# Moving the degree chain, the chunk keys and the join into the tail of the message passes, with filler matmuls and reordered start-up work

A Trainium2 kernel in raw Bass, reviewed for correctness before it was run.

## The reference

~~~python
import numpy as np
import jax
import jax.numpy as jnp
def _softmax(x, axis=-1):
    return jax.nn.softmax(x, axis=axis)
def _gelu(x):
    return jax.nn.gelu(x, approximate=True)
def _silu(x):
    return jax.nn.silu(x)
def _sigmoid(x):
    return jax.nn.sigmoid(x)
def _layernorm(x, axis=-1, eps=1e-05):
    m = jnp.mean(x, axis=axis, keepdims=True)
    v = jnp.var(x, axis=axis, keepdims=True)
    return (x - m) / jnp.sqrt(v + eps)
def _scatter_add(tgt, idx, src, axis=0):
    return tgt.at[idx].add(src)
def _segment_sum(src, seg, n):
    return jax.ops.segment_sum(src, seg, n)
kernel_name = 'mk_gnn_resnorm_d2_gnn_r32_5f3256'
def setup_inputs(seed: int=0):
    np.random.seed(seed)
    _w = jnp.asarray
    def _rec_inputs():
        import jax
        import jax.numpy as jnp
        _gk = jax.random.key(seed)
        x = -0.0003713 + 1 * jax.random.normal(jax.random.fold_in(_gk, 1), (3125, 128), jnp.float32)
        _s = jax.random.randint(jax.random.fold_in(_gk, 2), (50000,), 0, 3125, jnp.int32)
        _d = jax.random.randint(jax.random.fold_in(_gk, 3), (50000,), 0, 3125, jnp.int32)
        _loop = jnp.arange(3125, dtype=jnp.int32)
        src = jnp.concatenate([_s, _d, _loop])
        dst = jnp.concatenate([_d, _s, _loop])
        _o = jnp.argsort(dst, stable=True)
        src = src[_o]
        dst = dst[_o]
        edge_attr_32 = 0.000312547 + 1.00004 * jax.random.normal(jax.random.fold_in(_gk, 11), (103125, 32), jnp.float32)
        edge_weight = jax.random.uniform(jax.random.fold_in(_gk, 13), (103125,), jnp.float32, 0.0, 1)
        return (x, src, dst, edge_attr_32, edge_weight)
    x, src, dst, edge_attr_32, edge_weight = _rec_inputs()
    def _L0_gnn_setup():
        import jax, jax.numpy as jnp
        import numpy as np
        N = 3125
        E = 15625
        C_IN = 128
        C_OUT = 128
        C_EDGE = 32
        MESSAGE_STEPS = 2
        def _xavier(key, fan_in, fan_out):
            limit = float(np.sqrt(6.0 / (fan_in + fan_out)))
            return jax.random.uniform(key, (fan_in, fan_out), jnp.float32, -limit, limit)
        key = jax.random.key(seed)
        k = jax.random.split(key, 6)
        x = jax.random.normal(k[0], (N, C_IN), jnp.float32)
        edge_index = jax.random.randint(k[1], (2, E), 0, N, jnp.int64)
        edge_attr = jax.random.normal(k[2], (E, C_EDGE), jnp.float32)
        We1 = _xavier(k[3], 2 * C_IN + C_EDGE, C_OUT)
        be1 = jnp.zeros((C_OUT,), jnp.float32)
        We2 = _xavier(k[4], C_OUT, C_OUT)
        be2 = jnp.zeros((C_OUT,), jnp.float32)
        bias = jnp.zeros((C_OUT,), jnp.float32)
        return {'x': x, 'edge_index': edge_index, 'edge_attr': edge_attr, 'We1': We1, 'be1': be1, 'We2': We2, 'be2': be2, 'bias': bias}
    _L0_gnn_all = _L0_gnn_setup()
    _L0_gnn_in = {k: v for k, v in _L0_gnn_all.items() if k in ('We1', 'be1', 'We2', 'be2', 'bias')}
    del _L0_gnn_all
    def _L1_gnn_setup():
        import jax, jax.numpy as jnp
        import numpy as np
        N_NODES = 3125
        N_EDGES = 100000
        D = 128
        def gcn_conv(x, weight, bias, edge_index, edge_weight):
            n = x.shape[0]
            src, dst = (edge_index[0], edge_index[1])
            loop = jnp.arange(n, dtype=src.dtype)
            src = jnp.concatenate([src, loop])
            dst = jnp.concatenate([dst, loop])
            ew = jnp.concatenate([edge_weight, jnp.ones((n,), dtype=edge_weight.dtype)])
            deg = jax.ops.segment_sum(ew, dst, num_segments=n)
            dinv = jnp.where(deg > 0, jax.lax.rsqrt(jnp.where(deg > 0, deg, 1.0)), 0.0)
            norm = dinv[src] * ew * dinv[dst]
            h = x @ weight.T
            msg = h[src] * norm[:, None]
            out = jax.ops.segment_sum(msg, dst, num_segments=n)
            return out + bias
        key = jax.random.key(seed)
        k1, k2, k3, k4, k5 = jax.random.split(key, 5)
        x = jax.random.normal(k1, (N_NODES, D), dtype=jnp.float32)
        weight = jax.random.normal(k2, (D, D), dtype=jnp.float32) * (1.0 / np.sqrt(D))
        bias = jax.random.normal(k3, (D,), dtype=jnp.float32) * 0.01
        edge_weight = jax.random.uniform(k4, (N_EDGES,), dtype=jnp.float32)
        edge_index = jax.random.randint(k5, (2, N_EDGES), 0, N_NODES, dtype=jnp.int64 if jax.config.jax_enable_x64 else jnp.int32)
        return {'x': x, 'weight': weight, 'bias': bias, 'edge_weight': edge_weight, 'edge_index': edge_index}
    _L1_gnn_all = _L1_gnn_setup()
    _L1_gnn_in = {k: v for k, v in _L1_gnn_all.items() if k in ('weight', 'bias')}
    del _L1_gnn_all
    return {'x': x, 'src': src, 'dst': dst, 'edge_attr_32': edge_attr_32, 'edge_weight': edge_weight, 'L0_gnn_We1': _L0_gnn_in['We1'], 'L0_gnn_be1': _L0_gnn_in['be1'], 'L0_gnn_We2': _L0_gnn_in['We2'], 'L0_gnn_be2': _L0_gnn_in['be2'], 'L0_gnn_bias': _L0_gnn_in['bias'], 'L1_gnn_weight': _L1_gnn_in['weight'], 'L1_gnn_bias': _L1_gnn_in['bias']}
def reference(x, src, dst, edge_attr_32, edge_weight, L0_gnn_We1, L0_gnn_be1, L0_gnn_We2, L0_gnn_be2, L0_gnn_bias, L1_gnn_weight, L1_gnn_bias):
    import jax
    import jax.numpy as jnp
    def _L0_gnn_ref(x, edge_index, edge_attr, We1, be1, We2, be2, bias):
        import jax, jax.numpy as jnp
        import numpy as np
        N = 3125
        E = 15625
        C_IN = 128
        C_OUT = 128
        C_EDGE = 32
        MESSAGE_STEPS = 2
        def _xavier(key, fan_in, fan_out):
            limit = float(np.sqrt(6.0 / (fan_in + fan_out)))
            return jax.random.uniform(key, (fan_in, fan_out), jnp.float32, -limit, limit)
        ei = edge_index[0]
        ej = edge_index[1]
        h = x
        for _ in range(MESSAGE_STEPS):
            h_i = h[ei]
            h_j = h[ej]
            edge_input = jnp.concatenate([h_i, h_j, edge_attr], axis=-1)
            m_ij = jax.nn.relu(edge_input @ We1 + be1) @ We2 + be2
            m = jax.ops.segment_sum(m_ij, ej, num_segments=N)
            h = h + m
        return h + bias
    def _L1_gnn_ref(x, weight, bias, edge_weight, edge_index):
        import jax, jax.numpy as jnp
        import numpy as np
        N_NODES = 3125
        N_EDGES = 100000
        D = 128
        def gcn_conv(x, weight, bias, edge_index, edge_weight):
            n = x.shape[0]
            src, dst = (edge_index[0], edge_index[1])
            loop = jnp.arange(n, dtype=src.dtype)
            src = jnp.concatenate([src, loop])
            dst = jnp.concatenate([dst, loop])
            ew = jnp.concatenate([edge_weight, jnp.ones((n,), dtype=edge_weight.dtype)])
            deg = jax.ops.segment_sum(ew, dst, num_segments=n)
            dinv = jnp.where(deg > 0, jax.lax.rsqrt(jnp.where(deg > 0, deg, 1.0)), 0.0)
            norm = dinv[src] * ew * dinv[dst]
            h = x @ weight.T
            msg = h[src] * norm[:, None]
            out = jax.ops.segment_sum(msg, dst, num_segments=n)
            return out + bias
        h = gcn_conv(x, weight, bias, edge_index, edge_weight)
        h = jax.nn.relu(h)
        h = h + x
        return h
    edge_index = jnp.stack([src, dst])
    x = _layernorm(x + _L0_gnn_ref(x, edge_index, edge_attr_32, L0_gnn_We1, L0_gnn_be1, L0_gnn_We2, L0_gnn_be2, L0_gnn_bias), axis=-1)
    x = _layernorm(x + _L1_gnn_ref(x, L1_gnn_weight, L1_gnn_bias, edge_weight, edge_index), axis=-1)
    return x
_drawn_inputs = setup_inputs
def setup_inputs(seed=0):
    import zlib
    import numpy as np
    out = dict(_drawn_inputs(seed))
    spreads = {'L0_gnn_be1': (0.0, 0.1), 'L0_gnn_be2': (0.0, 0.1), 'L0_gnn_bias': (0.0, 2.0)}
    factors = {'edge_weight': 21.334, 'L1_gnn_bias': 8.0}
    for name, (base, spread) in spreads.items():
        noise = np.random.default_rng([zlib.crc32(name.encode()), seed]).standard_normal(out[name].shape)
        drawn = base * np.exp(spread * noise) if base else spread * noise
        out[name] = jnp.asarray(drawn.astype(out[name].dtype))
    for name, factor in factors.items():
        out[name] = (out[name] * factor).astype(out[name].dtype)
    return out
~~~

## The kernel before

This version passed the check below.

Parts that the change does not touch are left out, as marked.

~~~python
import concourse.bass as bass
from concourse import mybir
from contextlib import ExitStack
P = 128
NODES = 3125
EDGES = 103125
CE = 32
TILES = 26
NPAD = TILES * P
CH = 8
HALF = CH // 2
GE = CH * P
NG = -(-EDGES // GE)
PAIRS = (NG - 1) // 2
W = 64
CW = 8
HI = -(-NODES // P)
MID = HI * P // 2
BATCHES = (NG - 5) // 4
OWN_AT = CH - 1
PARTS4 = [(0, 6), (6, 6), (12, 6), (18, 7)]
KEYS = HI * CW
NWIN = -(-NODES // W)
OFF = 8191
BLK = 2 * P
NBLK = NPAD // BLK
EPS = 1e-5
TURN = "EPPEPEP" * 2
SIZE = {"E": 2, "P": 1}
def groups_in(items):
    return sum(SIZE[kind] for kind in items)
TG = groups_in(TURN)
TURNS = NG // TG
E_TURN, P_TURN = TURN.count("E"), TURN.count("P")
E_LAST = E_TURN * TURNS
P_LAST = P_TURN * TURNS
E_LAG, P_LAG = 3, 2
QUADS = [(q, min(4, TILES - q)) for q in range(0, TILES, 4)]
PIECES = [(t, min(7, TILES - t)) for t in range(0, TILES, 7)]
OUT_ACT = [t for t in range(1, 20, 2)]
OUT_DVE = [t for t in range(TILES) if t not in OUT_ACT]
OUTS = [(0, 1), (1, 1), (2, 2)] + QUADS[1:]
FULL = NODES // P
REST = NODES - FULL * P
def build(nc, xT, src_g, src_em, src_row, dst_row, dst_em, w_em, eaT, We1, be1, We2, be2, bias0, W1T, bias1,
          out, p_dram, q_dram, z_dram, base_dram, span_dram, cbase_dram):
    f32, bf16, f16, i32 = mybir.dt.float32, mybir.dt.bfloat16, mybir.dt.float16, mybir.dt.int32
    ALU, ACT, AX = mybir.AluOpType, mybir.ActivationFunctionType, mybir.AxisListType
    ctx = ExitStack()
    with ctx:
        def sb(name, shape, dt=f32):
            return ctx.enter_context(nc.sbuf_tensor(name, shape, dt))
        def sem(name):
            return ctx.enter_context(nc.semaphore(name))
# ... lines 55 to 157 left out
        ps = ctx.enter_context(nc.psum_tensor("ps", [P, 8, 512], f32))
        def hot_bf(s):
            return hot[s][:, :, 1, :].bitcast(bf16)[:, :, 0:W]
        def ps_pre(s, h):
            return ps[:, 2 * s + h, :]
        def ps_agg(s):
            return ps[:, 4 + s, 0:W]
        def ps_cw(s):
            return ps[0:4, 4 + s, W:2 * W]
        ps_own = ps[:, 6, :]
        ps_ids = ps[:, 7, :].bitcast(f16)[:, 0:4 * P]
        const_in = sem("const_in")
        meta_in = sem("meta_in")
        grp_in = sem("grp_in")
        x_in = [sem(f"x_in{i}") for i in range(len(PIECES))]
        xs_in = sem("xs_in")
        wpq_in = sem("wpq_in")
        be1_in = sem("be1_in")
        base_out = sem("base_out")
        base_in = sem("base_in")
# ... lines 178 to 278 left out
        USES = [PAIRS + 1, PAIRS]
        TAILS = [3 * USES[0] + 2, 3 * USES[1] + 2]
# ... lines 281 to 328 left out
        LAST_USE = 2 * (PAIRS + 1) + P_LAST // 2 + 1
# ... lines 330 to 509 left out
        def _(pe):
# ... lines 511 to 531 left out
            for p in range(3):
                if p < 2:
                    for a, copied, done in ((0, p_copied, p_mm), (1, q_copied, q_mm)):
                        for j in range(TILES // 2):
# ... lines 536 to 541 left out
                            for t in (2 * j, 2 * j + 1):
                                if a == 0 and p == 0 and t % PIECES[0][1] == 0:
                                    pe.wait_ge(x_in[t // PIECES[0][1]], 16)
                                mm = nc.tensor.matmul(ps[:, 4 * a + j % 4, (t % 2) * P:(t % 2 + 1) * P],
                                                      hT[:, t * P:(t + 1) * P], wpq[:, a, :], start=True, stop=True)
                            mm.then_inc(done, 1)
                    pe.wait_ge(p_copied, 13 * (p + 1))
                    pe.wait_ge(q_copied, 13 * (p + 1))
                if p == 0:
                    pe.wait_ge(flag_ready, 1)
                    fast = pe.value_load(flag[0:1, 0:1], min_val=0, max_val=1)
                    pe.wait_ge(const_in, 16 * 5)
                    pe.wait_ge(pool_const, 10)
                    pe.wait_ge(dve_const, 8)
                    for s in range(2):
                        pe.wait_ge(rhs_const[s], 16)
                if p == 1:
                    for t in range(TILES):
                        mm = nc.tensor.matmul(ps[:, 7, t:t + 1], cw[:, t * P:(t + 1) * P], parts[:, 0:1],
                                              start=True, stop=True)
                    mm.then_inc(deg_mm, 1)
                with pe.If(fast == 1):
                    def turn_ids(q):
                        for i in range(4):
                            col = own_ids[:, bass.ds(q * 4 + 3 + i, 1)].to_broadcast([P, P])
                            tr = nc.tensor.transpose(ps_ids[:, i * P:(i + 1) * P], col, ident16[:, :])
                        tr.then_inc(ids_turned, 1)
                    def own_part(j, q):
# ... lines 570 to 573 left out
                        if j == 0:
                            if not (p == 0 and type(q) is int and q == 0):
                                pe.wait_ge(own_copied, batch(p, q))
                            if type(q) is int and q == 0:
                                pe.wait_ge(part_left, 2 * len(QUADS) * (p + 1))
                                pe.wait_ge(part_cut, 2 * len(QUADS) * (p + 1))
                        t0, n = PARTS4[j]
                        for t in range(t0, t0 + n):
                            for k in range(3):
                                mm = nc.tensor.matmul(ps_own, p_part[k][:, t, :],
                                                      shot[j % 2][:, t - t0, :, :].rearrange("p j e -> p (j e)"),
                                                      start=(t == 0 and k == 0), stop=(t == HI - 1 and k == 2))
                        mm.then_inc(own_mm, 1)
                    def products(g, s, k, j, q):
                        n = nth(p, g)
                        pe.wait_ge(oht_made, n + 1)
                        pe.wait_ge(ea_in[s], 16 * used(p, s, k))
                        pe.wait_ge(qw_in[s], 16 * used(p, s, k))
                        for h in range(2):
                            if again(p, g):
                                pe.wait_ge(pre_added, 2 * (n - 2) + h + 1)
                            last = pre_products(s, h, own=is_own(g))
                            if h == 1 and is_own(g):
                                pe.wait_ge(own_copied, batch(p, q))
                                last = nc.tensor.matmul(ps_pre(s, 1)[:, (OWN_AT % HALF) * P:], own_rows[:, j, :],
                                                        ident[:, :], start=False, stop=True)
# ... lines 600 to 611 left out
                        pe.wait_ge(relu_done, 2 * n + 2)
                        sum_products(p, s, HALF, CH).then_inc(scat_mm, 1)
                    def step(g, s, k, j, q):
                        if q is not None:
                            own_part(j, q)
                        if type(g) is not int:
                            products(g + 1, 1 - s, k + s, (j + 1) % 4, q + 1 if j == 3 else q)
                        elif g < NG - 1:
                            products(g + 1, 1 - s, k + s, (g + 2) % 4, (g + 2) // 4)
                        sums(g, s)
                    def adjacency(q, m, first):
                        n = q * 2 + m
                        for b in range(CH // 2):
                            if b % 2 == 0:
                                pe.wait_ge(ehot_made, 2 * n + b // 2 + 1)
                            if not (first and m == 0):
                                pe.wait_ge(adj_copied, (n - 1) * (CH // 2) + b + 1)
                            for c in (2 * b, 2 * b + 1):
                                mm = nc.tensor.matmul(ps[:, b, (c % 2) * KEYS:(c % 2 + 1) * KEYS],
                                                      low[m][:, c, :], khot[m][:, c, :], start=True, stop=True)
                            mm.then_inc(adj_mm, 1)
                    def block_sums(q, slot, first):
                        pe.wait_ge(adj_copied, (q + 1) * CH)
                        if not first:
                            pe.wait_ge(part_copied, q)
                        for t in range(HI):
                            mm = nc.tensor.matmul(ps[:, 6, 0:P], blocks[slot][:, t, :], node_b[:, t, :],
                                                  start=(t == 0), stop=(t == HI - 1))
                        mm.then_inc(part_mm, 1)
                    def merge_sums(q, slot, added):
                        pe.wait_ge(part_copied, q + 1)
# ... lines 643 to 647 left out
                    def scatter3(m, slot, i, at, added):
                        for h in range(2):
                            pe.wait_ge(rows_in[slot][h], rows_of3(h, i, at) if at is not None else
                                       rows_before3(slot, h) + 16 * HALF * (P_LAST // 2 + 1))
                        pe.wait_ge(photw_made, m + 1)
# ... lines 653 to 661 left out
                        adjacency(n, 0, start and r == 0)
                        if not (start and r < 2):
                            merge_sums(n - 2, (r + 1) % 3, None if start and r == 2 else adds(i, at))
                        if not (start and r < 1):
                            block_sums(n - 1, (r + 1) % 2, start and r == 1)
                        adjacency(n, 1, False)
                    if p < 2:
                        if p == 0:
                            pe.wait_ge(ids_kept, 2)
                        else:
                            pe.wait_ge(dchain, 1)
                        turn_ids(0)
                        products(0, 0, 1, 1, 0)
                        own_part(0, 0)
                        groups(pe, step)
                    else:
                        turns(pe, step3)
                        done = TG * TURNS - 2 * E_LAG - P_LAG
                        merge_sums(E_LAST - 2, (E_LAST - 2) % 3, done + 2)
                        block_sums(E_LAST - 1, 1, False)
                        merge_sums(E_LAST - 1, (E_LAST - 1) % 3, done + 6)
                        scatter3(P_LAST, 0, None, None, done + 3)
                with pe.Else():
                    with pe.Fori(0, NG) as g:
                        n = nth(p, g)
                        if p < 2:
                            pe.wait_ge(g_lhs, n + 1)
                            pe.wait_ge(g_ea, 16 * (n + 1))
                            pe.wait_ge(g_qw, 16 * (n + 1))
                            for h in range(2):
                                last = pre_products(0, h)
                            last.then_inc(g_pre, 1)
                            pe.wait_ge(g_relu, n + 1)
# ... lines 695 to 700 left out
                def counted(b):
                    if b >= 4:
                        pe.wait_ge(cb_added, b - 3)
                    nc.tensor.matmul(ps[:, b % 4, 0:BLK], be2_row[:, :], cw[:, b * BLK:(b + 1) * BLK],
                                     start=True, stop=True).then_inc(cb_mm, 1)
                def updated(b):
                    nc.tensor.matmul(ps[:, 4 + b % 4, 0:BLK], we2[:, :], aggT[:, b * BLK:(b + 1) * BLK],
                                     start=True, stop=True).then_inc(m_mm, 1)
                if p == 0:
                    pe.wait_ge(agg_clear, 1)
# ... lines 711 to 715 left out
                if p == 1:
                    pe.wait_ge(agg_clear, 3)
                    pe.wait_ge(dchain, 1)
                    for b in range(NBLK + 2):
                        if b < NBLK:
# ... lines 721 to 746 left out
            for q, (t0, n) in enumerate(QUADS):
                if q >= 4:
                    pe.wait_ge(y_scaled, QUADS[q - 4][0] + QUADS[q - 4][1])
                for t in range(t0, t0 + n):
                    mm = nc.tensor.matmul(ps[:, q % 4, (t - t0) * P:(t - t0 + 1) * P],
                                          aggT[:, t * P:(t + 1) * P], w1t[:, :], start=True, stop=True)
                mm.then_inc(y_mm, 1)
        @block.scalar
        def _(act):
# ... lines 756 to 762 left out
            for p in range(3):
                if p < 2:
# ... lines 765 to 776 left out
                    if p == 0:
                        act.wait_ge(flag_ready, 1)
                        fast = act.value_load(flag[0:1, 0:1], min_val=0, max_val=1)
                    if p == 0:
                        act.wait_ge(meta_in, 48)
                        for k in range(3):
                            if k:
                                act.wait_ge(w_split, 2 * k)
                            split_weight(k)
                    else:
                        act.wait_ge(dchain, 3)
                        nc.scalar.activation(dtmp[:, :], dtmp[:, :], ACT.Sqrt).then_inc(ln_std, 1)
                    with act.If(fast == 1):
                        def one_hots(g, s, k):
                            n = nth(p, g)
                            act.wait_ge(dbc_in[s], 16 * used(p, s, k))
                            if again(p, g):
                                act.wait_ge(pre_mm, 2 * (n - 1))
                            nc.scalar.activation(lhs[s][0:W, :], dbc[s][:, :], ACT.Abs,
# ... lines 796 to 799 left out
                        def relu(g, s, k, j, q):
                            if type(g) is not int or g < NG - 1:
                                one_hots(g + 1, 1 - s, k + s)
                            if j == 3 and q is not None:
                                act.wait_ge(own_mm, batch(p, q) * 4 + 4)
                                nc.scalar.copy(own_rows[:, :, :], ps_own.rearrange("p (j e) -> p j e", e=P)
                                               ).then_inc(own_copied, 1)
                            n = nth(p, g)
                            added = gathered(g)
                            act.wait_ge(pre_added, 2 * n + 1)
                            m = msg[s][:, 0:HALF, :]
                            nc.scalar.activation(m, m, ACT.Relu).then_inc(relu_done, 1)
                            act.wait_ge(pre_added, 2 * n + 2)
                            if added < CH:
                                nc.scalar.activation(msg[s][:, added, :], ps_pre(s, 1)[:, (added % HALF) * P:], ACT.Relu)
                            m = msg[s][:, HALF:added, :]
                            nc.scalar.activation(m, m, ACT.Relu).then_inc(relu_done, 1)
                        for q, (t0, n) in enumerate(QUADS):
                            n = min(n, HI - t0)
                            nc.scalar.copy(p_part[0][:, t0:t0 + n, :], node_a[:, t0:t0 + n, :]).then_inc(part_cut, 1)
                        for q, (t0, n) in enumerate(QUADS):
                            n = min(n, HI - t0)
                            act.wait_ge(part_left, 2 * len(QUADS) * p + q + 1)
                            nc.scalar.copy(p_part[1][:, t0:t0 + n, :], rest[:, t0:t0 + n, :]).then_inc(part_cut, 1)
                        act.wait_ge(rel_ready, 2)
                        one_hots(0, 0, 1)
                        groups(act, relu)
                    with act.Else():
                        with act.Fori(0, NG) as g:
                            act.wait_ge(g_add, 2 * nth(p, g) + 2)
                            nc.scalar.activation(msg[0][:, :, :], msg[0][:, :, :], ACT.Relu).then_inc(g_relu, 1)
                if p == 1:
                    act.wait_ge(p_out, 2 * 16 * len(QUADS))
                    for q, (t0, n) in enumerate(QUADS):
                        act.wait_ge(u_tr, q + 1)
                        nc.scalar.copy(node_a[:, t0:t0 + n, :],
                                       ps[:, q % 4, 0:n * P].rearrange("p (t f) -> p t f", f=P)).then_inc(u_copied, 1)
                    act.wait_ge(ln_var, TILES)
                    nc.scalar.activation(std[:, :], mv[:, :, 1], ACT.Sqrt, bias=eps[:, 0:1]).then_inc(ln_std, 1)
# ... lines 839 to 843 left out
                    for q, (t0, n) in enumerate(QUADS):
                        act.wait_ge(z_tr, q + 1)
                        nc.scalar.copy(aggT[:, t0 * P:(t0 + n) * P], ps[:, q % 4, 0:n * P]).then_inc(z_copied, 1)
            def twice_x():
                act.wait_ge(ln_scale, 4)
# ... lines 849 to 851 left out
            with act.If(fast == 1):
                def copy_block(q, m, slot, first):
                    if not first:
                        act.wait_ge(part_mm, q - 1)
                    for b in range(CH // 2):
                        act.wait_ge(adj_mm, (q * 2 + m) * (CH // 2) + b + 1)
                        k = (m * CH + 2 * b) * CW
                        nc.scalar.copy(blocks[slot][:, :, k:k + 2 * CW].rearrange("p t (c j) -> p c t j", c=2),
                                       ps[:, b, 0:2 * KEYS].rearrange("p (c t j) -> p c t j", c=2, t=HI)
                                       ).then_inc(adj_copied, 1)
                def copy_sums(q, first):
                    act.wait_ge(part_mm, q + 1)
                    if not first:
                        act.wait_ge(merge_mm, q)
                    nc.scalar.copy(part[:, :], ps[:, 6, 0:P]).then_inc(part_copied, 1)
                def step3(i, at, g, n):
                    r = TURN[:at].count(TURN[at])
# ... lines 869 to 901 left out
        def _(dve):
            V = nc.vector
            V.memset(hT[:, NODES:NPAD], 0.0).then_inc(dve_const, 1)
            V.memset(be2_row[:, :], 0.0).then_inc(dve_const, 1)
            V.memset(parts[:, :], 1.0).then_inc(dve_const, 1)
            dve.wait_ge(dve_const, 3)
            V.memset(parts[0:1, :], 0.0).then_inc(dve_const, 1)
            V.memset(ones[:, :], 1.0).then_inc(dve_const, 1)
            V.memset(eps[:, :], EPS).then_inc(dve_const, 1)
            for s in range(2):
# ... lines 912 to 914 left out
            dve.wait_ge(grp_in, 16)
            V.tensor_reduce(cmin[:, :], dgrp, AX.X, ALU.min).then_inc(bounds, 1)
            V.scalar_tensor_tensor(dreal, dgrp, float(NODES), dgrp, ALU.is_lt, ALU.mult
                                   ).then_inc(bounds, 1)
            dve.wait_ge(bounds, 2)
            V.tensor_reduce(cmax[:, :], dreal, AX.X, ALU.max).then_inc(bounds, 1)
            V.tensor_reduce(bmin[:, :], cmin[:, :], AX.X, ALU.min).then_inc(bounds, 1)
            V.tensor_copy(cint[:, :], cmin[:, :]).then_inc(bounds, 1)
            dve.wait_ge(bounds, 5)
            V.tensor_reduce(bmax[:, :], cmax[:, :], AX.X, ALU.max).then_inc(bounds, 1)
            V.tensor_tensor(cspan[:, :], cmax[:, :], cmin[:, :], ALU.subtract).then_inc(bounds, 1)
            V.tensor_copy(bint[:, :], bmin[:, :]).then_inc(bounds, 1)
            dve.wait_ge(bounds, 8)
            V.tensor_tensor(spans[:, 0:1], bmax[:, :], bmin[:, :], ALU.subtract).then_inc(bounds, 1)
            V.tensor_reduce(spans[:, 1:2], cspan[:, :], AX.X, ALU.max).then_inc(bounds, 1)
            def flags():
                dve.wait_ge(base_in, 64)
                V.tensor_reduce(span_max[:, :], span_row[:, :].rearrange("a (n k) -> a k n", k=2), AX.X, ALU.max
                                ).then_inc(bounds, 1)
                dve.wait_ge(bounds, 11)
                V.tensor_single_scalar(fits[:, 0:1], span_max[:, 0:1], float(W), ALU.is_lt).then_inc(bounds, 1)
                V.tensor_single_scalar(fits[:, 1:2], span_max[:, 1:2], float(CW), ALU.is_lt).then_inc(bounds, 1)
                dve.wait_ge(bounds, 13)
                V.tensor_tensor(flag[:, :], fits[:, 0:1], fits[:, 1:2], ALU.mult).then_inc(flag_ready, 1)
            def chunk_keys():
                V.tensor_single_scalar(src_hi, srcs, 7, ALU.arith_shift_right).then_inc(chunk_ready, 1)
                V.tensor_single_scalar(srcs, srcs, P - 1, ALU.bitwise_and).then_inc(chunk_ready, 1)
                V.tensor_tensor(key[:, :], dsts[:, :], cbase, ALU.subtract).then_inc(chunk_ready, 1)
                V.tensor_scalar(lane_hi[:, :], lane[:, :], CH * CW - 1, CW.bit_length() - 1, ALU.bitwise_and,
                                ALU.arith_shift_right).then_inc(chunk_ready, 1)
                V.tensor_single_scalar(lane_lo[:, :], lane[:, :], CW - 1, ALU.bitwise_and).then_inc(chunk_ready, 1)
                dve.wait_ge(chunk_ready, 5)
                V.tensor_copy(lo[:, :], srcs).then_inc(chunk_ready, 1)
                V.scalar_tensor_tensor(key[:, :], src_hi, float(CW), key[:, :], ALU.mult, ALU.add
                                       ).then_inc(chunk_ready, 1)
                V.tensor_copy(lane_hif[:, :], lane_hi[:, :]).then_inc(chunk_ready, 1)
                V.tensor_copy(lane_lof[:, :], lane_lo[:, :]).then_inc(chunk_ready, 1)
                dve.wait_ge(chunk_ready, 9)
                V.tensor_scalar(mine[:, :], iota_row[:, 0:CH], lane_hif[:, 0:1], None, ALU.is_equal
                                ).then_inc(chunk_ready, 1)
                dve.wait_ge(chunk_ready, 10)
                V.tensor_tensor(picked.rearrange("r (g c) -> r g c", c=CH), cbase.rearrange("r (g c) -> r g c", c=CH),
                                mine[:, :].unsqueeze(1).to_broadcast([P, NG, CH]), ALU.mult).then_inc(chunk_ready, 1)
                dve.wait_ge(chunk_ready, 11)
                V.tensor_reduce(mcol[:, :], picked.rearrange("r (g c) -> r g c", c=CH), AX.X, ALU.add
                                ).then_inc(chunk_ready, 1)
                dve.wait_ge(chunk_ready, 12)
# ... lines 962 to 970 left out
            def weigh(s, g):
                return V.tensor_tensor(hot[s][:, :, 1, :], hot[s][:, :, 0, :],
                                       ws[:, bass.ds(g * CH, CH)].unsqueeze(2).to_broadcast([P, CH, W]), ALU.mult)
            def join():
                dve.wait_ge(m_added, NBLK)
                dve.wait_ge(cb_added, NBLK)
                V.scalar_tensor_tensor(xTs[:, :], hT[:, :], bias0_col[:, 0:1], xTs[:, :], ALU.add, ALU.add
                                       ).then_inc(x_joined, 1)
                dve.wait_ge(ln_std, 1)
                V.reciprocal(dtmp[:, :], dtmp[:, :]).then_inc(dchain, 1)
                dve.wait_ge(dchain, 4)
                V.tensor_tensor(dinv[:, :], dtmp[:, :], dmask[:, :], ALU.mult).then_inc(dchain, 1)
            def fast_steps(eng, scatter_hots, table_parts, vector_step, add_window, p):
                scatter_hots(0, 0)
# ... lines 985 to 998 left out
            for p in range(3):
                if p < 2:
# ... lines 1001 to 1008 left out
                    if p == 0:
# ... lines 1010 to 1013 left out
                        V.tensor_scalar(base_p[:, :], base_bc[:, :], iota_col[:, 0:1], None, ALU.add
                                        ).then_inc(rel_ready, 1)
                        dve.wait_ge(meta_in, 48)
                        V.tensor_tensor(drel[:, :].rearrange("p (g c) -> p g c", c=CH),
                                        dsts[:, :].rearrange("p (g c) -> p g c", c=CH),
                                        base_bc[:, :].unsqueeze(2).to_broadcast([P, NG, CH]), ALU.subtract
                                        ).then_inc(rel_ready, 1)
                    if p == 0:
                        V.tensor_scalar(own_ids[:, :].unsqueeze(2),
                                        srcs.rearrange("r (g c) -> r g c", c=CH)[:, :, OWN_AT:], float(MID), None,
                                        ALU.subtract).then_inc(ids_kept, 1)
                        V.tensor_copy(ident16[:, :], ident[:, :]).then_inc(ids_kept, 1)
                        weight_left(0)
                        weight_left(1)
                        dve.wait_ge(w_kept, 3)
                        dve.wait_ge(rel_ready, 2)
                        dve.wait_ge(dve_const, 8)
                        dve.wait_ge(const_in, 16 * 5)
                    else:
                        dve.wait_ge(deg_mm, 1)
                        V.tensor_scalar_add(deg[:, :], ps[:, 7, 0:TILES], 1.0).then_inc(dchain, 1)
                        dve.wait_ge(dchain, 1)
                        V.tensor_single_scalar(dmask[:, :], deg[:, :], 0.0, ALU.is_gt).then_inc(dchain, 1)
                        dve.wait_ge(dchain, 2)
                        V.tensor_copy(dtmp[:, :], ones[:, 0:1].to_broadcast([P, TILES])).then_inc(bounds, 1)
                        dve.wait_ge(bounds, 14)
                        V.copy_predicated(dtmp[:, :], dmask[:, :].bitcast(mybir.dt.uint32), deg[:, :]
                                          ).then_inc(dchain, 1)
                        dve.wait_ge(agg_clear, 2)
                with dve.If(fast == 1):
                    def add_window(g, s):
                        n = nth(p, g)
                        dve.sem_inc(passed, 1)
                        b = dve.value_load(base_row[0:1, bass.ds(g, 1)], min_val=0, max_val=NODES - 1)
                        dve.wait_ge(scat_mm, n + 1)
                        if p == 0:
                            c = cw[:, bass.ds(b, W)]
                            V.tensor_tensor(c, c, ps_cw(s), ALU.add)
                        a = aggT[:, bass.ds(b, W)]
# ... lines 1053 to 1061 left out
                    def table_parts():
# ... lines 1063 to 1069 left out
                        for q, (t0, n) in enumerate(QUADS):
                            n = min(n, HI - t0)
                            dve.wait_ge(part_cut, base + len(QUADS) + q + 1)
                            V.tensor_tensor(p_part[2][:, t0:t0 + n, :], rest[:, t0:t0 + n, :],
                                            p_part[1][:, t0:t0 + n, :], ALU.subtract).then_inc(part_left, 1)
                        dve.wait_ge(part_left, base + 2 * len(QUADS))
                        dve.wait_ge(p_out, 16 * len(QUADS) * (p + 1))
                        own_hots(0, 0)
                        own_hots(1, 0)
                    def own_hots(j, q):
                        done = batch(p, q) * 4 + j
                        if j == 0:
                            dve.wait_ge(ids_turned, batch(p, q) + 1)
                        if not (p == 0 and type(q) is int and q == 0 and j < 2):
                            dve.wait_ge(own_mm, done - 1)
                        t0, n = PARTS4[j]
                        for t in range(t0, t0 + n):
                            last = V.tensor_scalar(shot[j % 2][:, t - t0, :, :].rearrange("p j e -> p (j e)"), ps_ids,
                                                   row_id[:, t:t + 1], None, ALU.is_equal)
                        last.then_inc(shot_made, 1)
                    def vector_step(g, s, k, j, q):
                        n = nth(p, g)
                        more = type(g) is not int or g < NG - 1
                        if q is not None and j < 3:
                            own_hots(j + 1, q)
                        elif q is not None and not (type(q) is int and q == BATCHES - 1):
                            own_hots(0, q + 1)
                        if again(p, g):
                            dve.wait_ge(scat_mm, n - 1)
                        for h in range(2):
                            dve.wait_ge(rows_in[s][h], rows_of(p, s, h, g, k))
                            dve.wait_ge(pre_mm, 2 * n + h + 1)
                            c0, c1 = h * HALF, min((h + 1) * HALF, gathered(g))
                            V.tensor_tensor(msg[s][:, c0:c1, :],
                                            ps_pre(s, h)[:, 0:(c1 - c0) * P].rearrange("p (c f) -> p c f", f=P),
                                            gat[s][:, c0:c1, :], ALU.add).then_inc(pre_added, 1)
                        if type(g) is not int or g > 0:
                            if again(p, g):
                                dve.wait_ge(agg_added, n - 1)
                            add_window(g - 1, 1 - s)
                        if more:
                            scatter_hots(g + 1, 1 - s)
                        if type(g) is int and g == 1:
                            (chunk_keys if p == 0 else join)()
                    def add_sums(kind, g, n, bank, before):
                        if before is None:
                            dve.wait_ge(z_copied, len(QUADS))
                        for m in range(SIZE[kind]):
                            dve.sem_inc(passed, 1)
                            b = dve.value_load(base_row[0:1, bass.ds(g + m, 1)], min_val=0, max_val=NODES - 1)
                            dve.wait_ge(merge_mm if kind == "E" else pscat_mm, n + 1)
                            if before is not None or m > 0:
                                dve.wait_ge(sums_added, m if before is None else before + m)
                            a = aggT[:, bass.ds(b, W)]
                            V.tensor_tensor(a, a, ps[:, bank, m * W:(m + 1) * W], ALU.add).then_inc(sums_added, 1)
                    def e_hots(g, q, m, first):
                        if not first:
                            dve.wait_ge(adj_mm, ((q - 1) * 2 + m + 1) * (CH // 2))
                        for c in range(CH):
# ... lines 1129 to 1132 left out
                            if c % HALF == HALF - 1:
                                last.then_inc(ehot_made, 1)
                    def e_windows(g, q, slot, first):
                        if not first:
                            dve.wait_ge(merge_mm, q - 2)
# ... lines 1138 to 1143 left out
                        last.then_inc(mrg_made, 1)
                    def p_hots(g, m, slot, first):
                        if not first:
                            dve.wait_ge(pscat_mm, m - 1)
# ... lines 1148 to 1184 left out
                        dve.wait_ge(sums_added, done)
                    if p < 2:
                        fast_steps(dve, scatter_hots, table_parts, vector_step, add_window, p)
                    V.memset(scratch[:, :], 0.0).then_inc(agg_clear, 1)
                with dve.Else():
                    if p == 2:
                        dve.wait_ge(z_copied, len(QUADS))
                        twice_x()
                    if p == 1:
                        join()
                    if p == 0:
                        chunk_keys()
                        V.memset(lhs[0][0:W, :], 0.0).then_inc(g_group, 1)
                    with dve.Fori(0, NG) as g:
                        n = nth(p, g)
                        dve.wait_ge(g_group, n + 1)
                        if p < 2:
                            V.tensor_single_scalar(idxd[:, :], dsts[:, bass.ds(g * CH, CH)], float(NPAD - 1),
                                                   ALU.min).then_inc(g_idxd, 1)
                            V.memset(iota_win[:, :], 0.0).then_inc(g_lhs, 1)
                            dve.wait_ge(g_rows, 16 * CH * (n + 1))
# ... lines 1206 to 1231 left out
                if p == 0:
                    dve.wait_ge(xs_in, 16)
                    dve.wait_ge(chunk_ready, 14)
                    for b in range(NBLK):
                        cols = slice(b * BLK, (b + 1) * BLK)
                        dve.wait_ge(cb_mm, b + 1)
                        V.tensor_tensor(xTs[:, cols], ps[:, b % 4, 0:BLK], xTs[:, cols], ALU.add).then_inc(cb_added, 1)
                        dve.wait_ge(m_mm, b + 1)
                        dve.wait_ge(cb_added, b + 1)
                        V.tensor_tensor(hT[:, cols], ps[:, 4 + b % 4, 0:BLK], xTs[:, cols], ALU.add
                                        ).then_inc(m_added, 1)
                if p == 1:
# ... lines 1244 to 1262 left out
                    dve.wait_ge(ln_rstd, 1)
                    dve.wait_ge(dchain, 5)
                    dve.wait_ge(ln_var, TILES)
                    V.tensor_tensor(zscale[:, :], rstd[:, :], dinv[:, :], ALU.mult).then_inc(ln_scale, 1)
# ... lines 1267 to 1280 left out
            for q, (t0, n) in enumerate(QUADS):
                y = node_a[:, t0:t0 + n, :]
                dve.wait_ge(y_scaled, t0 + n)
                V.tensor_tensor(y, y, bias1_bc[:, :].unsqueeze(1).to_broadcast([P, n, P]), ALU.add).then_inc(y_made, 1)
                dve.wait_ge(y_made, 2 * q + 1)
                V.scalar_tensor_tensor(y, y, 0.0, x1[:, t0:t0 + n, :], ALU.max, ALU.add).then_inc(y_made, 1)
# ... lines 1287 to 1301 left out
def kernel(**inputs):
# ... lines 1303 to 1324 left out
    args = {n: nc.dram_tensor(n, a.shape, mybir.dt.from_np(a.dtype), kind="ExternalInput").ap()
            for n, a in arrays.items()}
    out = nc.dram_tensor("out", (NODES, P), f32, kind="ExternalOutput").ap()
    scratch = {n: nc.dram_tensor(n, (NPAD, P), f32, kind="Internal").ap() for n in ("p_dram", "q_dram", "z_dram")}
    build(nc, out=out, base_dram=nc.dram_tensor("base_dram", (NG,), i32, kind="Internal").ap(),
          cbase_dram=nc.dram_tensor("cbase_dram", (NG * CH,), i32, kind="Internal").ap(),
          span_dram=nc.dram_tensor("span_dram", (2 * NG,), f32, kind="Internal").ap(), **scratch, **args)
# ... lines 1332 to 1334 left out
~~~

## The change

The change takes work off the start of the two message passes. The 26 degree matmuls, their vector and scalar follow-ups, the join and the chunk keys move from the head of a pass to its last peeled groups, where the engines have slack. The degree result goes to unused columns of PSUM bank 4, so the id transposes in bank 7 need not wait for it. In the last groups, extra matmuls into the idle own-row bank keep the PE clock high, and the first one-hots of pass 1 and the first vector step are reordered to start sooner.

~~~diff
--- before.py
+++ after.py
@@ -17,8 +17,9 @@
 HI = -(-NODES // P)
 MID = HI * P // 2
 BATCHES = (NG - 5) // 4
 OWN_AT = CH - 1
+DEG_AT = 4 * BATCHES - 3
 PARTS4 = [(0, 6), (6, 6), (12, 6), (18, 7)]
 KEYS = HI * CW
 NWIN = -(-NODES // W)
 OFF = 8191
@@ -164,8 +165,9 @@
             return ps[:, 4 + s, 0:W]
         def ps_cw(s):
             return ps[0:4, 4 + s, W:2 * W]
         ps_own = ps[:, 6, :]
+        ps_deg = ps[:, 4, P:P + TILES]
         ps_ids = ps[:, 7, :].bitcast(f16)[:, 0:4 * P]
         const_in = sem("const_in")
         meta_in = sem("meta_in")
         grp_in = sem("grp_in")
@@ -554,11 +556,11 @@
                     pe.wait_ge(pool_const, 10)
                     pe.wait_ge(dve_const, 8)
                     for s in range(2):
                         pe.wait_ge(rhs_const[s], 16)
-                if p == 1:
+                def degree_products():
                     for t in range(TILES):
-                        mm = nc.tensor.matmul(ps[:, 7, t:t + 1], cw[:, t * P:(t + 1) * P], parts[:, 0:1],
+                        mm = nc.tensor.matmul(ps_deg[:, t:t + 1], cw[:, t * P:(t + 1) * P], parts[:, 0:1],
                                               start=True, stop=True)
                     mm.then_inc(deg_mm, 1)
                 with pe.If(fast == 1):
                     def turn_ids(q):
@@ -583,8 +585,15 @@
                                 mm = nc.tensor.matmul(ps_own, p_part[k][:, t, :],
                                                       shot[j % 2][:, t - t0, :, :].rearrange("p j e -> p (j e)"),
                                                       start=(t == 0 and k == 0), stop=(t == HI - 1 and k == 2))
                         mm.then_inc(own_mm, 1)
+                    def keep_clock():
+                        pe.wait_ge(own_copied, batch(p, BATCHES))
+                        for t in range(6):
+                            for k in range(3):
+                                nc.tensor.matmul(ps_own, p_part[k][:, t, :],
+                                                 shot[0][:, t, :, :].rearrange("p j e -> p (j e)"),
+                                                 start=True, stop=True)
                     def products(g, s, k, j, q):
                         n = nth(p, g)
                         pe.wait_ge(oht_made, n + 1)
                         pe.wait_ge(ea_in[s], 16 * used(p, s, k))
@@ -617,9 +626,13 @@
                         if type(g) is not int:
                             products(g + 1, 1 - s, k + s, (j + 1) % 4, q + 1 if j == 3 else q)
                         elif g < NG - 1:
                             products(g + 1, 1 - s, k + s, (g + 2) % 4, (g + 2) // 4)
+                        if q is None:
+                            keep_clock()
                         sums(g, s)
+                        if p == 1 and type(g) is int and g == DEG_AT:
+                            degree_products()
                     def adjacency(q, m, first):
                         n = q * 2 + m
                         for b in range(CH // 2):
                             if b % 2 == 0:
@@ -667,10 +680,8 @@
                         adjacency(n, 1, False)
                     if p < 2:
                         if p == 0:
                             pe.wait_ge(ids_kept, 2)
-                        else:
-                            pe.wait_ge(dchain, 1)
                         turn_ids(0)
                         products(0, 0, 1, 1, 0)
                         own_part(0, 0)
                         groups(pe, step)
@@ -681,8 +692,10 @@
                         block_sums(E_LAST - 1, 1, False)
                         merge_sums(E_LAST - 1, (E_LAST - 1) % 3, done + 6)
                         scatter3(P_LAST, 0, None, None, done + 3)
                 with pe.Else():
+                    if p == 1:
+                        degree_products()
                     with pe.Fori(0, NG) as g:
                         n = nth(p, g)
                         if p < 2:
                             pe.wait_ge(g_lhs, n + 1)
@@ -782,9 +795,9 @@
                         for k in range(3):
                             if k:
                                 act.wait_ge(w_split, 2 * k)
                             split_weight(k)
-                    else:
+                    def degree_roots():
                         act.wait_ge(dchain, 3)
                         nc.scalar.activation(dtmp[:, :], dtmp[:, :], ACT.Sqrt).then_inc(ln_std, 1)
                     with act.If(fast == 1):
                         def one_hots(g, s, k):
@@ -813,19 +826,26 @@
                             if added < CH:
                                 nc.scalar.activation(msg[s][:, added, :], ps_pre(s, 1)[:, (added % HALF) * P:], ACT.Relu)
                             m = msg[s][:, HALF:added, :]
                             nc.scalar.activation(m, m, ACT.Relu).then_inc(relu_done, 1)
+                            if p == 1 and type(g) is int and g == DEG_AT + 2:
+                                degree_roots()
                         for q, (t0, n) in enumerate(QUADS):
                             n = min(n, HI - t0)
                             nc.scalar.copy(p_part[0][:, t0:t0 + n, :], node_a[:, t0:t0 + n, :]).then_inc(part_cut, 1)
+                        if p == 1:
+                            one_hots(0, 0, 1)
                         for q, (t0, n) in enumerate(QUADS):
                             n = min(n, HI - t0)
                             act.wait_ge(part_left, 2 * len(QUADS) * p + q + 1)
                             nc.scalar.copy(p_part[1][:, t0:t0 + n, :], rest[:, t0:t0 + n, :]).then_inc(part_cut, 1)
-                        act.wait_ge(rel_ready, 2)
-                        one_hots(0, 0, 1)
+                        if p == 0:
+                            act.wait_ge(rel_ready, 2)
+                            one_hots(0, 0, 1)
                         groups(act, relu)
                     with act.Else():
+                        if p == 1:
+                            degree_roots()
                         with act.Fori(0, NG) as g:
                             act.wait_ge(g_add, 2 * nth(p, g) + 2)
                             nc.scalar.activation(msg[0][:, :, :], msg[0][:, :, :], ACT.Relu).then_inc(g_relu, 1)
                 if p == 1:
@@ -935,9 +955,9 @@
                 V.tensor_single_scalar(fits[:, 0:1], span_max[:, 0:1], float(W), ALU.is_lt).then_inc(bounds, 1)
                 V.tensor_single_scalar(fits[:, 1:2], span_max[:, 1:2], float(CW), ALU.is_lt).then_inc(bounds, 1)
                 dve.wait_ge(bounds, 13)
                 V.tensor_tensor(flag[:, :], fits[:, 0:1], fits[:, 1:2], ALU.mult).then_inc(flag_ready, 1)
-            def chunk_keys():
+            def chunk_lanes():
                 V.tensor_single_scalar(src_hi, srcs, 7, ALU.arith_shift_right).then_inc(chunk_ready, 1)
                 V.tensor_single_scalar(srcs, srcs, P - 1, ALU.bitwise_and).then_inc(chunk_ready, 1)
                 V.tensor_tensor(key[:, :], dsts[:, :], cbase, ALU.subtract).then_inc(chunk_ready, 1)
                 V.tensor_scalar(lane_hi[:, :], lane[:, :], CH * CW - 1, CW.bit_length() - 1, ALU.bitwise_and,
@@ -948,8 +968,9 @@
                 V.scalar_tensor_tensor(key[:, :], src_hi, float(CW), key[:, :], ALU.mult, ALU.add
                                        ).then_inc(chunk_ready, 1)
                 V.tensor_copy(lane_hif[:, :], lane_hi[:, :]).then_inc(chunk_ready, 1)
                 V.tensor_copy(lane_lof[:, :], lane_lo[:, :]).then_inc(chunk_ready, 1)
+            def chunk_columns():
                 dve.wait_ge(chunk_ready, 9)
                 V.tensor_scalar(mine[:, :], iota_row[:, 0:CH], lane_hif[:, 0:1], None, ALU.is_equal
                                 ).then_inc(chunk_ready, 1)
                 dve.wait_ge(chunk_ready, 10)
@@ -1029,18 +1050,19 @@
                         dve.wait_ge(rel_ready, 2)
                         dve.wait_ge(dve_const, 8)
                         dve.wait_ge(const_in, 16 * 5)
                     else:
-                        dve.wait_ge(deg_mm, 1)
-                        V.tensor_scalar_add(deg[:, :], ps[:, 7, 0:TILES], 1.0).then_inc(dchain, 1)
-                        dve.wait_ge(dchain, 1)
-                        V.tensor_single_scalar(dmask[:, :], deg[:, :], 0.0, ALU.is_gt).then_inc(dchain, 1)
-                        dve.wait_ge(dchain, 2)
-                        V.tensor_copy(dtmp[:, :], ones[:, 0:1].to_broadcast([P, TILES])).then_inc(bounds, 1)
-                        dve.wait_ge(bounds, 14)
-                        V.copy_predicated(dtmp[:, :], dmask[:, :].bitcast(mybir.dt.uint32), deg[:, :]
-                                          ).then_inc(dchain, 1)
                         dve.wait_ge(agg_clear, 2)
+                def degrees():
+                    dve.wait_ge(deg_mm, 1)
+                    V.tensor_scalar_add(deg[:, :], ps_deg, 1.0).then_inc(dchain, 1)
+                    dve.wait_ge(dchain, 1)
+                    V.tensor_single_scalar(dmask[:, :], deg[:, :], 0.0, ALU.is_gt).then_inc(dchain, 1)
+                    dve.wait_ge(dchain, 2)
+                    V.tensor_copy(dtmp[:, :], ones[:, 0:1].to_broadcast([P, TILES])).then_inc(bounds, 1)
+                    dve.wait_ge(bounds, 14)
+                    V.copy_predicated(dtmp[:, :], dmask[:, :].bitcast(mybir.dt.uint32), deg[:, :]
+                                      ).then_inc(dchain, 1)
                 with dve.If(fast == 1):
                     def add_window(g, s):
                         n = nth(p, g)
                         dve.sem_inc(passed, 1)
@@ -1089,9 +1111,12 @@
                         last.then_inc(shot_made, 1)
                     def vector_step(g, s, k, j, q):
                         n = nth(p, g)
                         more = type(g) is not int or g < NG - 1
-                        if q is not None and j < 3:
+                        first = type(g) is int and g == 0
+                        if first:
+                            pass
+                        elif q is not None and j < 3:
                             own_hots(j + 1, q)
                         elif q is not None and not (type(q) is int and q == BATCHES - 1):
                             own_hots(0, q + 1)
                         if again(p, g):
@@ -1108,10 +1133,18 @@
                                 dve.wait_ge(agg_added, n - 1)
                             add_window(g - 1, 1 - s)
                         if more:
                             scatter_hots(g + 1, 1 - s)
-                        if type(g) is int and g == 1:
-                            (chunk_keys if p == 0 else join)()
+                        if first:
+                            own_hots(j + 1, q)
+                        if p == 0 and type(g) is int and g == DEG_AT + 2:
+                            chunk_lanes()
+                        if p == 0 and type(g) is int and g == DEG_AT + 3:
+                            chunk_columns()
+                        if p == 1 and type(g) is int and g == DEG_AT + 1:
+                            degrees()
+                        if p == 1 and type(g) is int and g == DEG_AT + 3:
+                            join()
                     def add_sums(kind, g, n, bank, before):
                         if before is None:
                             dve.wait_ge(z_copied, len(QUADS))
                         for m in range(SIZE[kind]):
@@ -1190,11 +1223,13 @@
                     if p == 2:
                         dve.wait_ge(z_copied, len(QUADS))
                         twice_x()
                     if p == 1:
+                        degrees()
                         join()
                     if p == 0:
-                        chunk_keys()
+                        chunk_lanes()
+                        chunk_columns()
                         V.memset(lhs[0][0:W, :], 0.0).then_inc(g_group, 1)
                     with dve.Fori(0, NG) as g:
                         n = nth(p, g)
                         dve.wait_ge(g_group, n + 1)
~~~

## The check

The check is the build for the chip, then a run in the instruction-level simulator with its race detector on. The run must end, and the outputs must be finite and agree with the reference within bounds. The ways it can end:

A. it passes
B. a data race: two accesses to the same memory (SBUF, PSUM or DRAM) that nothing orders, a PSUM bank conflict among them
C. a semaphore race: a wait that different increments can meet, or an increment or clear that is not ordered with a wait and can change what the wait sees
D. deadlock or hang: instructions wait on each other for ever, whether the build finds the cycle, the simulator stops, or the run times out
E. NaN or inf turns up in an output or on the way
F. wrong values: finite, but they differ from the reference by more than the check allows
G. a read of memory that was never written or still holds another tile's data, or an access out of bounds
H. the build refuses the kernel: no space, an operand or instruction that the hardware rules do not allow, or a check of the builder such as low-precision accumulation
I. the chip stops the program with an error

## The review, before the run

Constants: NG = 101, BATCHES = 24, DEG_AT = 93. In `step`, group g has j = (g+1)%4 and q = (g+1)//4. Group 93 is therefore j = 2, q = 23, with s = 1, and q is None from g = 95. The test `type(q) is int and q == BATCHES - 1` implies that batch 23 is peeled, so groups 91 to 100 should be Python ints and the new hooks are emitted.

**PSUM bank 4 (least trusted).** `ps_deg = ps[:, 4, P:P + TILES]` shares a bank with `ps_agg(0)`, columns 0:64. The bytes are disjoint, but the bank and all four quadrants are the same. The Trainium skill's PSUM page says that PE and VectorE on one bank and quadrant collide even at disjoint columns, and must be ordered by bank.

- First pair: `degree_products()` follows `sums(93, 1)` on PE. DVE reads bank 4 in `add_window(92, 0)`, inside `vector_step(93)` and after the two adds that raise `pre_added`.
  - `sums(93)` visibly waits for `relu_done`, which needs only those adds.
  - Reuse of bank 5 needs window 91, not window 92. No visible wait puts window 92 before the degree matmuls.
- Second pair: `degrees()` reads `ps_deg` at the end of `vector_step(94)`, after `add_window(93, 1)` and `scatter_hots(95)`.
  - PE's `sums(94, 0)` writes bank 4 once the relus of 94 are done, and these depend on adds earlier in the same vector step.
  - PE waits for `dchain` only in the pass-1 tail. The old `pe.wait_ge(dchain, 1)` before `turn_ids(0)` is gone, and nothing replaces it around `sums(94, 0)`.
- `own_part(3, 23)` and `products(95)` stand between in PE time, so a real overlap may be rare, but that is timing, not order.
- The visible older code orders each bank as a whole. ACT reads the leftover column of `ps_pre(s, 1)` only after `pre_added` 2n+2, and `adjacency` waits per bank. This is the first visible place to break that habit.

**Values in bank 4.** Every degree matmul is start and stop, and it runs after a finished group. The later start in `sums(94)` clears bits, not data. Only the tail's `updated` overwrites the columns, behind `dchain` ≥ 1. Values are safe.

**Bank 7.** PE passes `q_copied` ≥ 26 before `turn_ids(0)` in pass 1, so dropping the `dchain` wait there is safe.

**`keep_clock`.** It waits for `own_copied` ≥ 24(p+1), already met by `products(95)`, so bank 6 is idle. `shot[0]` tiles 0..5 were written by `own_hots(2, 23)`. Later visible writers of `shot` and `p_part` come behind later PE increments. Safe unless a hidden alias exists.

**Deadlock.**
- `deg_mm` comes in PE step 93, and DVE waits for it at the end of 94.
- ACT waits for `dchain` 3 after relu 95, and DVE waits for `ln_std` 1 at the end of 96. There is no cycle.
- `own_hots(2, 0)`, moved to the end of `vector_step(0)`, needs `own_mm` 1 from `own_part(0, 0)`, issued before PE step 0. Its result is needed only in step 1.

**Counts.** `dchain` still runs 1..5, `bounds` reaches 14 and `ln_std` 1 belongs to the degree root. `chunk_ready` runs 9, then 10 and up, in the old order, and the pass-0 tail still waits for 14.

**Early `one_hots(0, 0, 1)` in pass 1.** ACT has already consumed pass-1 P products, which PE issues after its last use of `lhs[0]`. `rel_ready` was met in pass 0. The `dbc` load should not depend on `part_cut`.

**Late `chunk_lanes`.** It overwrites `srcs` at group 95 instead of 1. `own_ids` was taken earlier, and readers that tolerated the early overwrite remain safe.

**`cw` and the join.** `cw` is final after pass 0 and covered by `agg_clear` 1. `hT` and `xTs` are not visibly written during pass 1 before the join.

**Numerics and build.** The degree arithmetic is unchanged, and the operand shapes match the earlier ones. The fallback path gets the same calls in a consistent order.

The remaining doubt is whether the detector judges PSUM by bank or by byte. By byte, everything closes.

A 35%, B 53%, C 2%, D 4%, E 1%, F 2%, G 1%, H 1%, I 1%.
Forecast: B.

## The result

The version failed with a data race.

~~~text
PsumBankConflict: PSUM bank conflict (core 0): PE WRITE(ps) and the earlier DVE READ(ps) both use PSUM bank 4, partitions 0-31, and nothing orders them: the earlier instruction is DVE instruction #2408 and engine PE is only synchronized with DVE instructions through #2407. Two engines may not access one 2048-byte PSUM bank within the same 32-partition quadrant at the same time, reads included and whether or not their bytes overlap (here partitions 0-127 on DVE and 0-127 on PE): the bank is one single-ported RAM per partition and the hardware does not arbitrate. On trn2 the NEFF runs to completion and NRT reports TRAINIUM_NC_ERROR_TYPE_PSUM_COLLISION (NRT_EXEC_COMPLETED_WITH_ERR, code 1004), a colliding read can return corrupted data and a colliding Activation or DVE write is mostly dropped; measured for every pairing of a PE write, an Activation read or write and a DVE read or write in one block, clean across quadrants and across banks. Order the two with a semaphore wait, or put them on different banks. (neuron-cc's scheduler fences such pairs, in a pass concourse does not run; Tile serializes the accesses to each PSUM bank.)
Prior Instruction I-9588 : DVE TensorTensor out=[dt.float32@aggT_set:R[DVE_tmp_9591][[3328, 128], [1, 64]]] in=[dt.float32@aggT_set:R[DVE_tmp_9591][[3328, 128], [1, 64]], dt.float32@ps_set+2048:[[4096, 128], [1, 64]]] op=AluOpType.add  update:S[agg_added]++1
Current Instruction I-4897 :  PE Matmult out=[dt.float32@ps_set+2176:[[4096, 128], [1, 1]]] in=[dt.float32@parts_set:[[1, 4], [1, 1]], dt.float32@cw_set:[[3328, 4], [1, 128]]] start_tensor_calc=True stop_tensor_calc=True tile_size=(32, 128) tile_position=(0, 0) 
~~~

## The repair

A later version passed the same check. Against the failing version:

~~~diff
--- before.py
+++ after.py
@@ -12,19 +12,19 @@
 GE = CH * P
 NG = -(-EDGES // GE)
 PAIRS = (NG - 1) // 2
 W = 64
 CW = 8
 HI = -(-NODES // P)
 MID = HI * P // 2
 BATCHES = (NG - 5) // 4
 OWN_AT = CH - 1
-DEG_AT = 4 * BATCHES - 3
+DEG_AT = 4 * BATCHES - 2
 PARTS4 = [(0, 6), (6, 6), (12, 6), (18, 7)]
 KEYS = HI * CW
 NWIN = -(-NODES // W)
 OFF = 8191
 BLK = 2 * P
 NBLK = NPAD // BLK
 EPS = 1e-5
 TURN = "EPPEPEP" * 2
 SIZE = {"E": 2, "P": 1}
@@ -160,19 +160,19 @@
         def hot_bf(s):
             return hot[s][:, :, 1, :].bitcast(bf16)[:, :, 0:W]
         def ps_pre(s, h):
             return ps[:, 2 * s + h, :]
         def ps_agg(s):
             return ps[:, 4 + s, 0:W]
         def ps_cw(s):
             return ps[0:4, 4 + s, W:2 * W]
         ps_own = ps[:, 6, :]
-        ps_deg = ps[:, 4, P:P + TILES]
+        ps_deg = ps[:, 7, 0:TILES]
         ps_ids = ps[:, 7, :].bitcast(f16)[:, 0:4 * P]
         const_in = sem("const_in")
         meta_in = sem("meta_in")
         grp_in = sem("grp_in")
         x_in = [sem(f"x_in{i}") for i in range(len(PIECES))]
         xs_in = sem("xs_in")
         wpq_in = sem("wpq_in")
         be1_in = sem("be1_in")
         base_out = sem("base_out")
~~~

## Which parts matter

Each of these was run through the same check:

- only the part of the repair at lines 21 to 21 (from `DEG_AT = 4 * BATCHES - 3`) of the failing version: failed with a data race ("PsumBankConflict: PSUM bank conflict (core 0): DVE READ(ps) and the earlier PE WRITE(ps) both use PSUM bank 4, partitions 0-31, and nothing orders them: the earlier instruction is PE instruction #8181 and engine DVE is only synchronized with PE instructions through #8171. Two engines may not access one 2048-byte PSUM bank within the same 32-partition quadrant at the same time, reads included and whether or not their bytes overlap (here partitions 0-127 on PE and 0-127 on DVE): the bank is one single-ported RAM per partition and the hardware does not arbi")
- only the part of the repair at lines 169 to 169 (from `ps_deg = ps[:, 4, P:P + TILES]`) of the failing version: passed the check

## Why

**The fault.** The line `ps_deg = ps[:, 4, P:P + TILES]` puts the degree results in PSUM bank 4. That bank also holds `ps_agg(0)`, defined by `return ps[:, 4 + s, 0:W]`, which DVE reads in `add_window`. The columns differ (128:154 against 0:64), but bank and quadrants are the same.

**Matching the message.** A partition row of `ps` is 4096 floats, eight banks of 512.
- `ps_set+2048` is bank 4, column 0. With width 64 and the update of `agg_added`, it is the aggregate add reading `ps_agg(0)`.
- `ps_set+2176` is bank 4, column 128, one column wide. With `cw` at offset 0 it is the degree matmul for t = 0.

**Order of events.**
- NG = 101 and BATCHES = 24, so `DEG_AT` is 93. Slots alternate from `products(0, 0, 1, 1, 0)`, so group 93 has s = 1.
- On PE, step 93 issues `sums(93, 1)` and then `degree_products()`. The last visible wait before them is `pe.wait_ge(relu_done, 2 * n + 2)`.
- That wait reaches back, through the relu, to DVE's second `pre_added` of `vector_step(93)`.
- In the same DVE step `add_window(g - 1, 1 - s)` comes next, as `add_window(92, 0)`. It reads bank 4 after the last DVE instruction PE is known to have waited for.

This fits PE being synchronized through #2407 while the read is #2408. The trip is counted from the code; the message does not name it.

**The repair.** Two lines changed, and the runs of parts separate them.
- Changing only line 169 to `ps_deg = ps[:, 7, 0:TILES]` passed, with `DEG_AT` still 93. That line alone cures the fault.
- Changing only `DEG_AT` to 94 failed with another race on bank 4, a DVE read against an earlier PE write. It is not needed for the check.

The bank change is a cure, not a way of silencing the checker. Window adds read only banks 4 and 5. The last visible DVE read of `ps_ids` is `own_hots(3, 23)`, at the start of `vector_step(93)`, before that step's `pre_added`. The existing chain `pre_added`, relu, `relu_done`, `sums(93, 1)` therefore puts it before the degree matmuls. `degrees()` then waits for `deg_mm`, and the pass-1 tail's `pe.wait_ge(dchain, 1)` stands before the next visible writes of bank 7. The run passed with no new wait.

**Why moving the group alone fails.** With `DEG_AT` = 94, the degree matmuls follow `sums(94, 0)` on PE. `add_window(94, 0)`, in `vector_step(95)`, waits for `scat_mm`, which is raised before the degree matmuls; `deg_mm` is awaited only later, in `degrees()`. So the window read and the degree writes are unordered. The printed gap, #8171 to #8181, fits ten instructions past that `scat_mm`, but the operands of that failure are not printed.

**Unrelated lines.** `keep_clock`, the earlier `one_hots(0, 0, 1)`, the moved `own_hots`, the split of `chunk_keys`, the moved join and the dropped `dchain` wait are all present in the run that passed.

**Not settled.** Each failing run printed one conflict, so no run shows whether `degrees()` reading bank 4 in step 94 was also unordered against `sums(94, 0)`. The visible lines show no wait for it, but some lines of `sums` are left out. A wait by PE for `agg_added` covering window 92 before the degree matmuls would order the reported pair (not run); it would not by itself answer that second pair. What the move to group 94 gains is not shown either.

## On a chip

It can do harm: the Trainium skill's PSUM page reports a hardware collision error (status 1004) for a TensorE write that meets a VectorE read of one bank and quadrant, disjoint columns included, and says that colliding readers mostly get wrong data. Here the reader feeds `aggT`, so a bad read would corrupt node sums. This needs the two to overlap in time; the relus and `sums(93, 1)` normally stand between them, and no run shown says whether they overlap.

## The review in hindsight

The forecast was right, and the first pair the review named is the one reported. The deciding step was: "No visible wait puts window 92 before the degree matmuls", reached by following `relu_done` back to `pre_added` and seeing that `add_window(92, 0)` comes after it on DVE.

One real flaw is the closing doubt, "whether the detector judges PSUM by bank or by byte". The review had already cited the rule that disjoint columns collide, and the older code orders whole banks. That left 35% on a pass, more than the analysis supported.

The second pair, `degrees()` against `sums(94, 0)`, is neither confirmed nor refuted by the runs. The statement that bank 7 is safe covered only the start of the pass. The same count at group 93 would have shown that bank 7 was already ordered there.

## What to carry to other kernels

When results move into spare columns of a PSUM bank, list every engine that touches that bank, not those columns, and find the wait that orders each pair in both directions. A producer's wait often reaches only part-way into another engine's step; count which instructions of that step come after the increment. Moving the work to another trip can merely exchange one unordered pair for another, as the code and the run with only `DEG_AT` changed indicate. Before adding a wait, check whether another bank's last access by each other engine already lies behind an existing chain, and whether its next access does too.
